# A change to a kernel

A Trainium2 kernel in Tile for eight cores. Each change is traced through the code before it is run; then its result is given, and at the end why.

## The inputs

From the reference program:

~~~python
kernel_name = 'mk_hybrid_d1_jaxref_r8_ea57d9'
~~~

The reference program's inputs, by name, type and shape, before any split over the cores:

~~~text
L0_attn_a_x: bfloat16 [4, 512, 128]
L0_attn_a_log_Lam_real: bfloat16 [64]
L0_attn_a_Lam_imag: bfloat16 [64]
L0_attn_a_B_real: bfloat16 [64, 128]
L0_attn_a_B_imag: bfloat16 [64, 128]
L0_attn_a_C_real: bfloat16 [128, 64]
L0_attn_a_C_imag: bfloat16 [128, 64]
L0_attn_a_D: bfloat16 [128]
L0_attn_a_log_dt: bfloat16 [1]
L0_attn_a_W_out: bfloat16 [128, 128]
L0_attn_a_b_out: bfloat16 [128]
L0_attn_b_Wq: bfloat16 [128, 1024]
L0_attn_b_Wk: bfloat16 [128, 1024]
L0_attn_b_Wv: bfloat16 [128, 1024]
L0_attn_b_Wo: bfloat16 [1024, 128]
L0_attn_b_rel_bias_table: bfloat16 [32, 16]
L0_ffn_router_w: bfloat16 [8, 128]
L0_ffn_w_gate: bfloat16 [8, 128, 256]
L0_ffn_w_up: bfloat16 [8, 128, 256]
L0_ffn_w_down: bfloat16 [8, 256, 128]
~~~

## The kernel

This version passes the check below. Lines that stand in the diff are not repeated here, as marked.

~~~python
import math
from concourse import mybir, bass
from concourse.masks import make_identity
from concourse.libnrt import get_dma_mask_from_physical, logical_to_physical_core_id, PhysicalAddress
F = mybir.dt.float32
B = mybir.dt.bfloat16
A = mybir.AluOpType
AF = mybir.ActivationFunctionType
Pool = mybir.EngineType.Pool
G = [list(range(8))]
MAGIC = 12582912.0
PI = "L0_attn_a_"
PB = "L0_attn_b_"
PF = "L0_ffn_"
def input_shard_spec():
    return {
        PI + "x": (("core_a", "core_b"), None, None),
        PB + "Wq": (None, "hbm"),
        PB + "Wk": (None, "hbm"),
        PB + "Wv": (None, "hbm"),
        PB + "Wo": ("hbm", None),
        PB + "rel_bias_table": (None, "hbm"),
    }
def rev(ap):
    d = [list(x) for x in ap.ap]
    st, n = d[-1]
    d[-1] = [-st, n]
    return bass.AP(tensor=ap.tensor, offset=ap.offset + st * (n - 1), ap=d)
def bucket_ranges():
    def bucket(rel):
        b = 16 if rel > 0 else 0
        rp = abs(rel)
        if rp < 8:
            return b + rp
        v = 8 + int(math.log(rp / 8.0) / math.log(16.0) * 8 + 1e-6)
        return b + min(v, 15)
    out = []
    rel = -255
    while rel <= 255:
        b = bucket(rel)
        e = rel
        while e + 1 <= 255 and bucket(e + 1) == b:
            e += 1
        out.append((rel, e, b))
# ... lines 45 to 53 stand in the diff
        tc.tile_pool(name="psS", bufs=2, space=bass.MemoryType.PSUM) as psS,
        tc.tile_pool(name="psO", bufs=2, space=bass.MemoryType.PSUM) as psO,
        tc.tile_pool(name="psM", bufs=2, space=bass.MemoryType.PSUM) as psM,
        tc.tile_pool(name="dr", bufs=1, space=bass.MemoryType.DRAM) as dr,
        nc.allow_non_contiguous_dma(reason="small parameter loads"),
    ):
        T = lambda shape, dt, name: sb.tile(shape, dt, name=name)
# ... lines 61 to 71 stand in the diff
        bc = T([128, 128], B, "bc")
        cc_ = T([128, 128], B, "cc_")
        wo_ = T([128, 128], B, "wo_")
# ... lines 75 to 105 stand in the diff
        wo = T([128, 4, 128], B, "wo")
        nc.sync.dma_start(out=wq[:], in_=w(PB + "Wq")[:, :])
        nc.sync.dma_start(out=wk[:], in_=w(PB + "Wk")[:, :])
        nc.sync.dma_start(out=wv[:], in_=w(PB + "Wv")[:, :])
        nc.sync.dma_start(out=wo[:], in_=w(PB + "Wo")[:, :].rearrange("(c p) d -> p c d", p=128))
        ident = T([128, 128], B, "ident")
# ... lines 112 to 418 stand in the diff
                    ti = (2 + i) if r & 1 else (1 - i)
                    send(arm, 0, fin[:, r // 2, ti, :], y[:, i, :], 2)
                if r == 0:
                    cc.wait_inc(cc.sems[2], 192, acquire=[fin[:]])
        of = outs[0][:, :, :].rearrange("b (t p) d -> p b t d", p=128)
        nc.sync.dma_start(out=of[0:64], in_=fin[0:64])
        nc.scalar.dma_start(out=of[64:128], in_=fin[64:128])
~~~

## The check

Each version is built for the chip and then run in the instruction-level simulator with its race detector on. The run must end, and the outputs must be finite and agree with the reference within bounds. A version can fail by a data race, a semaphore race, a deadlock, NaN or inf, wrong values, a read of memory that it has not written, or a refusal by the build. The simulator fills memory that was never written with NaN and refuses most reads of bytes that still belong to an earlier tile. Tile gives a tile its slot at its first write; tiles of one tag take their slots in the order in which the code first writes them, while other ready work may be reordered; a deadlock over slots is found when the kernel is built.

## Change 1, to the kernel above

~~~diff
--- before.py
+++ after.py
@@ -45,9 +45,13 @@
         rel = e + 1
     return out
 def kernel(tc, ins, outs):
+    with tc.manual_schedule():
+        emit(tc, ins, outs)
+def emit(tc, ins, outs):
     nc = tc.nc
     V, S, PE, GP = nc.vector, nc.scalar, nc.tensor, nc.gpsimd
     w = lambda k: ins[k]
+    TWO_PI = 2 * math.pi
     with (
         tc.tile_pool(name="sb", bufs=1) as sb,
         tc.tile_pool(name="rot", bufs=2) as rot,
@@ -61,11 +65,7 @@
         bigps = lambda shape, dt=F: psS.tile(shape, dt, name="big", tag="big")
         ops = lambda shape, dt=F: psO.tile(shape, dt, name="o", tag="o")
         mps = lambda shape, dt=F: psM.tile(shape, dt, name="m", tag="m")
-        pid = nc.partition_id()
-        half = pid & 1
-        off = [half + 1, half * 3]
         xs = T([128, 4, 128], B, "xs")
-        nc.sync.dma_start(out=xs[:], in_=w(PI + "x")[0].rearrange("(t p) d -> p t d", p=128))
         lamr = T([128, 1], B, "lamr")
         lami = T([128, 1], B, "lami")
         ldt = T([128, 1], B, "ldt")
@@ -75,31 +75,30 @@
         dd = T([128, 1], B, "dd")
         bo = T([1, 128], B, "bo")
         rw8 = T([8, 128], B, "rw8")
-        for k in range(2):
-            nc.scalar.dma_start(out=lami[64 * k:64 * k + 64, :], in_=w(PI + "Lam_imag")[:].unsqueeze(1))
-            nc.gpsimd.dma_start(out=lamr[64 * k:64 * k + 64, :], in_=w(PI + "log_Lam_real")[:].unsqueeze(1))
+        tabT = T([16, 32], B, "tabT")
+        ctab = T([16, 1], B, "ctab")
+        nc.sync.dma_start(out=xs[:], in_=w(PI + "x")[0].rearrange("(t p) d -> p t d", p=128))
         nc.scalar.dma_start(out=ldt[:], in_=w(PI + "log_dt")[:].unsqueeze(0).to_broadcast([128, 1]))
+        def dup(name):
+            a = w(PI + name)[:]
+            return bass.AP(tensor=a.tensor, offset=a.offset, ap=[[0, 2], [1, 64], [1, 1]])
+        nc.scalar.dma_start(out=lami[:], in_=dup("Lam_imag"))
+        S.preload_act_table(AF.Ln)
+        nc.gpsimd.dma_start(out=lamr[:], in_=dup("log_Lam_real"))
         nc.sync.dma_start(out=bc[0:64, :], in_=w(PI + "B_real")[:, :])
         nc.sync.dma_start(out=bc[64:128, :], in_=w(PI + "B_imag")[:, :])
+        nc.sync.dma_start(out=wo_[:], in_=w(PI + "W_out")[:, :])
         nc.sync.dma_start(out=cc_[:, 0:64], in_=w(PI + "C_real")[:, :])
         nc.sync.dma_start(out=cc_[:, 64:128], in_=w(PI + "C_imag")[:, :])
-        nc.sync.dma_start(out=wo_[:], in_=w(PI + "W_out")[:, :])
-        nc.scalar.dma_start(out=dd[:], in_=w(PI + "D")[:].unsqueeze(1))
-        nc.scalar.dma_start(out=bo[:], in_=w(PI + "b_out")[:].unsqueeze(0))
+        nc.sync.dma_start(out=dd[:], in_=w(PI + "D")[:].unsqueeze(1))
+        nc.sync.dma_start(out=bo[:], in_=w(PI + "b_out")[:].unsqueeze(0))
         nc.sync.dma_start(out=rw8[:], in_=w(PF + "router_w")[:, :])
-        tabT = T([16, 32], B, "tabT")
-        ctab = T([16, 1], B, "ctab")
-        tb = w(PB + "rel_bias_table")
-        for v in range(2):
-            nc.gpsimd.dma_start(out=tabT[8 * v:8 * v + 8, :], in_=tb[:, :].rearrange("b h -> h b"))
-            r = half * 16 + 15 if v == 0 else half * (-16) + 31
-            nc.gpsimd.dma_start(out=ctab[8 * v:8 * v + 8, :], in_=tb[bass.ds(r, 1), :].rearrange("b h -> h b"))
         wg = T([128, 8, 256], B, "wg")
         wu = T([128, 8, 256], B, "wu")
         wd = T([128, 8, 2, 128], B, "wd")
-        nc.scalar.dma_start(out=wg[:], in_=w(PF + "w_gate")[:, :, :].rearrange("e d h -> d e h"))
-        nc.scalar.dma_start(out=wu[:], in_=w(PF + "w_up")[:, :, :].rearrange("e d h -> d e h"))
-        nc.scalar.dma_start(out=wd[:], in_=w(PF + "w_down")[:, :, :].rearrange("e (p t) d -> p e t d", t=2))
+        nc.sync.dma_start(out=wg[:], in_=w(PF + "w_gate")[:, :, :].rearrange("e d h -> d e h"))
+        nc.sync.dma_start(out=wu[:], in_=w(PF + "w_up")[:, :, :].rearrange("e d h -> d e h"))
+        nc.sync.dma_start(out=wd[:], in_=w(PF + "w_down")[:, :, :].rearrange("e (p t) d -> p e t d", t=2))
         wq = T([128, 512], B, "wq")
         wk = T([128, 512], B, "wk")
         wv = T([128, 512], B, "wv")
@@ -112,307 +111,436 @@
         make_identity(nc, ident[:])
         it = T([128, 512], F, "it")
         GP.iota(it[:], [[1, 512]], base=0, channel_multiplier=0, allow_small_or_imprecise_dtypes=True)
-        econ = T([128, 1], F, "econ")
-        V.memset(econ[:], math.e)
+        tb = w(PB + "rel_bias_table")[:, :]
+        for v in range(2):
+            nc.gpsimd.dma_start(out=tabT[8 * v:8 * v + 8, :], in_=tb.rearrange("b h -> h b"))
+        nc.gpsimd.dma_start(out=ctab[:], in_=bass.AP(tensor=tb.tensor, offset=tb.offset + 15 * 8, ap=[[128, 2], [1, 8], [1, 1]]))
+        pid = nc.partition_id()
+        half = pid & 1
+        off = [half + 1, half * 3]
+        sgn = half * 2 - 1
+        ones1 = T([1, 128], B, "ones1")
+        V.memset(ones1[:], 1.0)
         nhalf = T([128, 4], F, "nhalf")
         V.memset(nhalf[:], -0.5)
-        sel = T([8, 8, 128], B, "sel")
-        GP.memset(sel[:], 1.0)
-        GP.affine_select(out=sel[:], in_=sel[:], pattern=[[1, 8], [0, 128]], compare_op=A.is_equal, fill=0.0, base=0, channel_multiplier=-1)
-        ones1 = T([1, 128], B, "ones1")
-        V.memset(ones1[:], 1.0)
-        S.preload_act_table(AF.Silu)
-        def ln_scale(src, n, nm):
-            st = T([128, n, 6], F, "st" + nm)
-            mv = T([128, n, 2], F, "mv" + nm)
-            rs = T([128, n], F, "rs" + nm)
-            for t in range(n):
-                V.bn_stats(st[:, t, :], src(t))
-                V.bn_aggr(mv[:, t, :], st[:, t, :])
-            ve = T([128, n], F, "ve" + nm)
-            V.tensor_scalar(ve[:], mv[:, :, 1], 1e-5, None, op0=A.add)
-            GP.tensor_tensor(rs[:], ve[:], nhalf[:, 0:n], op=A.pow)
-            return mv, rs
+        epsc = T([128, 1], F, "epsc")
+        V.memset(epsc[:], 1e-5)
+        hpi = T([128, 1], F, "hpi")
+        V.memset(hpi[:], math.pi / 2)
         dt = T([128, 1], F, "dt")
-        mg = T([128, 1], F, "mg")
+        ndt = T([128, 1], F, "ndt")
+        ea = T([128, 1], F, "ea")
         rho = T([128, 1], F, "rho")
         th = T([128, 1], F, "th")
         kk = T([128, 1], F, "kk")
         ft = T([128, 1], F, "ft")
-        GP.tensor_tensor(dt[:], econ[:], ldt[:], op=A.pow)
-        GP.tensor_tensor(mg[:], econ[:], lamr[:], op=A.pow)
-        V.tensor_scalar(mg[:], mg[:], dt[:], -1.0, op0=A.mult, op1=A.mult)
-        GP.tensor_tensor(rho[:], econ[:], mg[:], op=A.pow)
-        V.tensor_tensor(th[:], lami[:], dt[:], op=A.mult)
-        V.tensor_scalar(kk[:], th[:], 1.0 / (2 * math.pi), MAGIC, op0=A.mult, op1=A.add)
-        V.tensor_scalar(kk[:], kk[:], MAGIC, None, op0=A.subtract)
+        st1 = T([128, 4, 6], F, "st1")
+        mv1 = T([128, 4, 2], F, "mv1")
+        rs1 = T([128, 4], F, "rs1")
+        S.activation(dt[:], ldt[:], AF.Exp)
         c1 = 6.28125
         c2 = 0.0019350051879882812
-        c3 = 2 * math.pi - c1 - c2
-        for c in (c1, c2, c3):
-            V.scalar_tensor_tensor(th[:], kk[:], -c, th[:], op0=A.mult, op1=A.add)
-        V.tensor_scalar(ft[:], th[:], 1.0 / (2 * math.pi), None, op0=A.mult)
-        tabs = []
-        for nm, ph in (("sin", 0.0), ("cos", 0.25)):
-            g = T([128, 512], F, "g" + nm)
-            nr = T([128, 512], F, "n" + nm)
-            tab = T([128, 512], B, "t" + nm)
-            V.tensor_scalar(g[:], it[:], ft[:], ph, op0=A.mult, op1=A.add)
-            V.tensor_scalar(nr[:], g[:], MAGIC, MAGIC, op0=A.add, op1=A.subtract)
-            V.tensor_tensor(g[:], g[:], nr[:], op=A.subtract)
-            S.activation(tab[:], g[:], AF.Sin, scale=2 * math.pi * (1 - 1e-6))
-            tabs.append(tab)
-        sin, cos = tabs
+        c3 = TWO_PI - c1 - c2
+        V.tensor_tensor(th[:], lami[:], dt[:], op=A.mult)
+        V.bn_stats(st1[:, 0, :], xs[:, 0, :])
+        V.tensor_scalar(kk[:], th[:], 1.0 / TWO_PI, MAGIC, op0=A.mult, op1=A.add)
+        V.bn_stats(st1[:, 1, :], xs[:, 1, :])
+        V.tensor_scalar(kk[:], kk[:], MAGIC, None, op0=A.subtract)
+        V.bn_stats(st1[:, 2, :], xs[:, 2, :])
+        V.scalar_tensor_tensor(th[:], kk[:], -c1, th[:], op0=A.mult, op1=A.add)
+        V.bn_stats(st1[:, 3, :], xs[:, 3, :])
+        V.scalar_tensor_tensor(th[:], kk[:], -c2, th[:], op0=A.mult, op1=A.add)
+        V.bn_aggr(mv1[:, 0, :], st1[:, 0, :])
+        V.bn_aggr(mv1[:, 1, :], st1[:, 1, :])
+        V.scalar_tensor_tensor(th[:], kk[:], -c3, th[:], op0=A.mult, op1=A.add)
+        V.bn_aggr(mv1[:, 2, :], st1[:, 2, :])
+        V.bn_aggr(mv1[:, 3, :], st1[:, 3, :])
+        V.tensor_scalar(ft[:], th[:], 1.0 / TWO_PI, None, op0=A.mult)
+        V.tensor_scalar(ndt[:], dt[:], -1.0, None, op0=A.mult)
+        S.activation(ea[:], lamr[:], AF.Exp)
         bT = mps([128, 128], B)
         PE.transpose(bT[:], bc[:], ident[:])
+        S.activation(rs1[:], mv1[:, :, 1], AF.Ln, bias=epsc[:])
+        S.activation(rs1[:], rs1[:], AF.Exp, scale=-0.5)
+        S.activation(rho[:], ea[:], AF.Exp, scale=ndt[:])
+        nct = T([16, 1], F, "nct")
+        GP.tensor_scalar(nct[:], ctab[:], -1.0, None, op0=A.mult)
+        etab = T([16, 32], F, "etab")
+        S.activation(etab[:], tabT[:], AF.Exp, bias=nct[:])
         b1 = T([128, 128], B, "b1")
         b2 = T([128, 128], B, "b2")
-        V.tensor_scalar(b1[:], bT[:], dt[:], None, op0=A.mult)
-        V.tensor_copy(b2[:, 0:64], b1[:, 64:128])
-        V.tensor_scalar(b2[:, 64:128], b1[:, 0:64], -1.0, None, op0=A.mult)
+        S.activation(b1[:], bT[:], AF.Copy, scale=dt[:])
+        S.activation(b2[:, 0:64], bT[:, 64:128], AF.Copy, scale=dt[:])
+        S.activation(b2[:, 64:128], bT[:, 0:64], AF.Copy, scale=ndt[:])
+        S.preload_act_table(AF.Silu)
+        g = T([128, 512], F, "g")
+        nr = T([128, 512], F, "nr")
+        ph = T([128, 512], F, "ph")
+        pa_ = T([128, 512], F, "pa_")
+        sin = T([128, 512], B, "sin")
+        cos = T([128, 512], B, "cos")
+        V.tensor_scalar(g[:], it[:], ft[:], None, op0=A.mult)
+        V.tensor_scalar(nr[:], g[:], MAGIC, MAGIC, op0=A.add, op1=A.subtract)
+        V.tensor_tensor(ph[:], g[:], nr[:], op=A.subtract)
+        S.activation(sin[:], ph[:], AF.Sin, scale=TWO_PI * (1 - 1e-6))
+        xT = T([128, 512], B, "xT")
+        xtp = mps([128, 512], B)
+        xn1 = T([128, 4, 128], B, "xn1")
+        for t in range(4):
+            V.tensor_scalar(xn1[:, t, :], xs[:, t, :], mv1[:, t, 0:1], rs1[:, t:t + 1], op0=A.subtract, op1=A.mult)
+            PE.transpose(xtp[:, 128 * t:128 * t + 128], xn1[:, t, :], ident[:])
+        V.scalar_tensor_tensor(pa_[:], ph[:], -1.0, ph[:], op0=A.mult, op1=A.max)
+        V.tensor_copy(xT[:], xtp[:])
+        S.activation(cos[:], pa_[:], AF.Sin, scale=-TWO_PI * (1 - 1e-6), bias=hpi[:])
+        u = bigps([128, 2, 512])
+        PE.matmul(u[:, 1, :], b2[:], xT[:], start=True, stop=True)
+        PE.matmul(u[:, 0, :], b1[:], xT[:], start=True, stop=True)
+        woT = T([128, 128], B, "woT")
+        m3 = T([128, 128], B, "m3")
+        cA = T([128, 128], B, "cA")
+        cB = T([128, 128], B, "cB")
+        m12 = T([128, 2, 128], B, "m12")
+        rwT = T([128, 8], B, "rwT")
         wT = mps([128, 128], B)
         PE.transpose(wT[:], wo_[:], ident[:])
-        woT = T([128, 128], B, "woT")
         S.copy(woT[:], wT[:])
-        m3 = T([128, 128], B, "m3")
         ddf = T([128, 1], F, "ddf")
         GP.tensor_copy(ddf[:], dd[:])
-        GP.tensor_scalar(m3[:], woT[:], ddf[:], None, op0=A.mult)
-        cA = T([128, 128], B, "cA")
-        cB = T([128, 128], B, "cB")
         GP.tensor_copy(cA[:, 0:64], cc_[:, 0:64])
         GP.tensor_scalar(cA[:, 64:128], cc_[:, 64:128], -1.0, None, op0=A.mult)
-        GP.tensor_copy(cB[:, 0:64], cA[:, 64:128])
+        GP.tensor_scalar(cB[:, 0:64], cc_[:, 64:128], -1.0, None, op0=A.mult)
         GP.tensor_scalar(cB[:, 64:128], cc_[:, 0:64], -1.0, None, op0=A.mult)
-        m1 = T([128, 128], B, "m1")
-        m2 = T([128, 128], B, "m2")
+        S.activation(m3[:], wT[:], AF.Copy, scale=ddf[:])
         mp = mps([128, 2, 128])
         PE.matmul(mp[:, 0, :], cA[:], woT[:], start=True, stop=True)
         PE.matmul(mp[:, 1, :], cB[:], woT[:], start=True, stop=True)
-        S.copy(m1[:], mp[:, 0, :])
-        S.copy(m2[:], mp[:, 1, :])
+        S.copy(m12[:], mp[:])
         rwp = mps([128, 8], B)
         PE.transpose(rwp[:], rw8[:], ident[0:8, 0:8])
-        rwT = T([128, 8], B, "rwT")
         S.copy(rwT[:], rwp[:])
-        mv, rs = ln_scale(lambda t: xs[:, t, :], 4, "1")
-        xT = T([128, 512], B, "xT")
-        xtp = mps([128, 512], B)
-        for t in range(4):
-            xn = rot.tile([128, 128], B, name="xn")
-            V.tensor_scalar(xn[:], xs[:, t, :], mv[:, t, 0:1], rs[:, t:t + 1], op0=A.subtract, op1=A.mult)
-            PE.transpose(xtp[:, 128 * t:128 * t + 128], xn[:], ident[:])
-        V.tensor_copy(xT[:], xtp[:])
-        u = bigps([128, 2, 512])
-        PE.matmul(u[:, 0, :], b1[:], xT[:], start=True, stop=True)
-        PE.matmul(u[:, 1, :], b2[:], xT[:], start=True, stop=True)
-        ua = T([128, 512], F, "ua")
-        ub = T([128, 512], F, "ub")
+        xo = T([128, 2, 128], B, "xo")
+        for i in range(2):
+            GP.tensor_copy(xo[:, i, :], xT[:, bass.ds(off[i] * 128, 128)])
+        ua = T([128, 512], B, "ua")
+        ub = T([128, 512], B, "ub")
         z = T([128, 512], B, "z")
+        V.tensor_tensor(ub[:], u[:, 1, :], sin[:], op=A.mult)
         V.tensor_tensor(ua[:], u[:, 0, :], cos[:], op=A.mult)
-        V.tensor_tensor(ub[:], u[:, 1, :], sin[:], op=A.mult)
         V.tensor_tensor(ua[:], ua[:], ub[:], op=A.add)
         V.tensor_tensor_scan(z[:], rho[:, 0:1].to_broadcast([128, 512]), ua[:], 0.0, op0=A.mult, op1=A.add)
         x1 = T([128, 2, 128], F, "x1")
+        oo = [ops([128, 128]) for _ in range(2)]
+        zz = T([128, 2, 2, 128], B, "zz")
+        for i in range(2):
+            PE.matmul(oo[i][:], xo[:, i, :], m3[:], start=True, stop=False)
+            PE.matmul(oo[i][:], ones1[:], bo[:], start=False, stop=False)
         for i in range(2):
             sl = bass.ds(off[i] * 128, 128)
-            zc = rot.tile([128, 128], B, name="zc")
-            zs = rot.tile([128, 128], B, name="zs")
-            xo = rot.tile([128, 128], B, name="xo")
-            V.tensor_tensor(zc[:], cos[:, sl], z[:, sl], op=A.mult)
-            V.tensor_tensor(zs[:], sin[:, sl], z[:, sl], op=A.mult)
-            V.tensor_copy(xo[:], xT[:, sl])
-            o = ops([128, 128])
-            PE.matmul(o[:], zc[:], m1[:], start=True, stop=False)
-            PE.matmul(o[:], zs[:], m2[:], start=False, stop=False)
-            PE.matmul(o[:], xo[:], m3[:], start=False, stop=False)
-            PE.matmul(o[:], ones1[:], bo[:], start=False, stop=True)
-            V.tensor_tensor(x1[:, i, :].unsqueeze(1), o[:].unsqueeze(1), xs[:, bass.ds(off[i], 1), :], op=A.add)
-        def moe(xin, out, nm, out_dt):
-            mv, rs = ln_scale(lambda t: xin[:, t, :], 2, "m" + nm)
-            hi = T([128, 2, 128], B, "hi" + nm)
-            lo = T([128, 2, 128], B, "lo" + nm)
+            V.tensor_tensor(zz[:, i, 0, :], cos[:, sl], z[:, sl], op=A.mult)
+            V.tensor_tensor(zz[:, i, 1, :], sin[:, sl], z[:, sl], op=A.mult)
+            PE.matmul(oo[i][:], zz[:, i, 0, :], m12[:, 0, :], start=False, stop=False)
+            PE.matmul(oo[i][:], zz[:, i, 1, :], m12[:, 1, :], start=False, stop=True)
+        for i in range(2):
+            V.tensor_tensor(x1[:, i, :].unsqueeze(1), oo[i][:].unsqueeze(1), xs[:, bass.ds(off[i], 1), :], op=A.add)
+        sel = T([8, 8, 128], B, "sel")
+        GP.memset(sel[:], 1.0)
+        GP.affine_select(out=sel[:], in_=sel[:], pattern=[[1, 8], [0, 128]], compare_op=A.is_equal, fill=0.0, base=0, channel_multiplier=-1)
+        ebs = T([16, 3, 256], B, "ebs")
+        eb = T([16, 512], B, "eb")
+        tt = T([128, 2, 8, 3, 128], B, "tt")
+        ebd = dr.tile([2, 24, 256], B, name="ebd")
+        def rel_tables():
+            GP.memset(ebs[:], 0.0)
+            for lo_, hi_, b in bucket_ranges():
+                GP.tensor_copy(eb[:, 255 - hi_:255 - lo_ + 1], etab[:, b:b + 1].to_broadcast([16, hi_ - lo_ + 1]))
+            for ei, e in enumerate((-1, 0, 1)):
+                GP.tensor_copy(ebs[:, ei, 0:255], eb[:, bass.ds(sgn * (128 * e) + 128, 255)])
+            nc.sync.dma_start(out=ebd[:].rearrange("v (h e) r -> (v h) (e r)", e=3), in_=ebs[:].rearrange("p e r -> p (e r)"))
+            for p in range(2):
+                v = half if p == 0 else 1 - half
+                src = ebd[bass.ds(v, 1)]
+                ap = bass.AP(tensor=src.tensor, offset=src.offset, ap=[[1, 128], [256, 24], [1, 128]])
+                nc.sync.dma_start(out=tt[:, p].rearrange("k h e j -> k (h e) j"), in_=ap)
+        def ln_stats(xin, nm):
+            st = T([128, 2, 6], F, "st" + nm)
+            mv = T([128, 2, 2], F, "mv" + nm)
+            ve = T([128, 2], F, "ve" + nm)
+            rs = T([128, 2], F, "rs" + nm)
+            xc = T([128, 2, 128], F, "xc" + nm)
+            for i in range(2):
+                V.bn_stats(st[:, i, :], xin[:, i, :])
+            for i in range(2):
+                V.bn_aggr(mv[:, i, :], st[:, i, :])
+            V.tensor_scalar(ve[:], mv[:, :, 1], 1e-5, None, op0=A.add)
+            GP.tensor_tensor(rs[:], ve[:], nhalf[:, 0:2], op=A.pow)
+            for i in range(2):
+                V.tensor_scalar(xc[:, i, :], xin[:, i, :], mv[:, i, 0:1], None, op0=A.subtract)
+            return xc, rs
+        def moe(xin, out, nm, after_stats=None, before_b=None):
+            S.preload_act_table(AF.Silu)
+            xc, rs = ln_stats(xin, "m" + nm)
+            if after_stats:
+                after_stats()
+            hl = T([128, 2, 2, 128], B, "hl" + nm)
             tp = mps([128, 2, 2, 128], B)
             hT = T([128, 2, 2, 128], B, "hT" + nm)
             for i in range(2):
-                xf = rot.tile([128, 128], F, name="xf")
-                V.tensor_scalar(xf[:], xin[:, i, :], mv[:, i, 0:1], rs[:, i:i + 1], op0=A.subtract, op1=A.mult)
-                V.tensor_copy(hi[:, i, :], xf[:])
-                V.tensor_tensor(lo[:, i, :], xf[:], hi[:, i, :], op=A.subtract)
-                PE.transpose(tp[:, 0, i, :], hi[:, i, :], ident[:])
-                PE.transpose(tp[:, 1, i, :], lo[:, i, :], ident[:])
-            V.tensor_copy(hT[:], tp[:])
+                V.tensor_scalar(hl[:, 0, i, :], xc[:, i, :], rs[:, i:i + 1], None, op0=A.mult)
+            for i in range(2):
+                V.scalar_tensor_tensor(hl[:, 1, i, :], xc[:, i, :], rs[:, i:i + 1], hl[:, 0, i, :], op0=A.mult, op1=A.subtract)
+            for k in range(2):
+                for i in range(2):
+                    PE.transpose(tp[:, k, i, :], hl[:, k, i, :], ident[:])
+                S.copy(hT[:, k], tp[:, k])
+            xT_ = hT[:, 0].rearrange("p i t -> p (i t)")
+            G_, U_ = [None] * 4, [None] * 4
+            slu = T([128, 4, 2, 2, 256], B, "slu" + nm)
+            h = T([128, 4, 2, 2, 256], B, "h" + nm)
+            usb = T([128, 4, 2, 256], B, "usb" + nm)
+            xg = T([128, 8, 256], B, "xg" + nm)
+            def gate(j):
+                G_[j] = bigps([128, 2, 2, 256])
+                for e in range(2):
+                    for t in range(2):
+                        PE.matmul(G_[j][:, e, t, :], wg[:, 2 * j + e, t::2], xT_, start=True, stop=True)
+            def up(j):
+                U_[j] = bigps([128, 2, 2, 256])
+                for e in (1, 0):
+                    for t in range(2):
+                        PE.matmul(U_[j][:, e, t, :], wu[:, 2 * j + e, t::2], xg[:, 2 * j + e, :], start=True, stop=True)
+            acc = [ops([128, 128]) for _ in range(2)]
+            def down(j):
+                for e in range(2):
+                    for i in range(2):
+                        for t in range(2):
+                            PE.matmul(acc[i][:], h[:, j, e, t, 128 * i:128 * i + 128], wd[:, 2 * j + e, t, :],
+                                      start=(j == 0 and e == 0 and t == 0), stop=(j == 3 and e == 1 and t == 1))
+            gate(0)
             lg = mps([128, 2, 8])
             for i in range(2):
-                PE.matmul(lg[:, i, :], hT[:, 0, i, :], rwT[:], start=True, stop=False)
-                PE.matmul(lg[:, i, :], hT[:, 1, i, :], rwT[:], start=False, stop=True)
+                for k in range(2):
+                    PE.matmul(lg[:, i, :], hT[:, k, i, :], rwT[:], start=(k == 0), stop=(k == 1))
+            gate(1)
             sg = T([128, 2, 8], F, "sg" + nm)
             m8 = T([128, 2, 8], F, "m8" + nm)
             sm = T([128, 2, 8], F, "sm" + nm)
             sr = T([128, 2], F, "sr" + nm)
             ge = T([128, 2, 8], B, "ge" + nm)
             S.activation(sg[:], lg[:], AF.Tanh, scale=0.5)
-            V.tensor_scalar(sg[:], sg[:], 0.5, 0.5, op0=A.mult, op1=A.add)
+            for j in range(2):
+                S.activation(slu[:, j], G_[j][:], AF.Silu)
             for i in range(2):
                 V.max(m8[:, i, :], lg[:, i, :])
+            V.tensor_scalar(sg[:], sg[:], 1.0, None, op0=A.add)
+            for i in range(2):
                 V.scalar_tensor_tensor(sm[:, i, :], lg[:, i, :], m8[:, i, 1:2], sg[:, i, :], op0=A.is_ge, op1=A.mult, accum_out=sr[:, i:i + 1])
-            V.tensor_scalar(sr[:], sr[:], 1e-10, None, op0=A.add)
+            V.tensor_scalar(sr[:], sr[:], 2e-10, None, op0=A.add)
             V.reciprocal(sr[:], sr[:])
+            for i in range(2):
+                V.tensor_scalar(ge[:, i, :], sm[:, i, :], sr[:, i:i + 1], None, op0=A.mult)
+            gate(2)
+            S.activation(slu[:, 2], G_[2][:], AF.Silu)
             gp = mps([8, 2, 128], B)
             for i in range(2):
-                V.tensor_scalar(ge[:, i, :], sm[:, i, :], sr[:, i:i + 1], None, op0=A.mult)
                 PE.transpose(gp[:, i, :], ge[:, i, :], ident[:])
             geT = T([8, 256], B, "geT" + nm)
             V.tensor_copy(geT[:], gp[:].rearrange("e i t -> e (i t)"))
-            xg = T([128, 8, 256], B, "xg" + nm)
-            for q in range(2):
-                gb = bigps([128, 4, 256])
-                for e in range(4):
-                    PE.matmul(gb[:, e, :], sel[:, 4 * q + e, :], geT[:], start=True, stop=True)
-                V.tensor_tensor(xg[:, 4 * q:4 * q + 4, :], gb[:], hT[:, 0].rearrange("p i t -> p (i t)").unsqueeze(1).to_broadcast([128, 4, 256]), op=A.mult)
-            acc = [ops([128, 128]) for _ in range(2)]
-            xT_ = hT[:, 0].rearrange("p i t -> p (i t)")
-            for e in range(8):
-                gu = bigps([128, 2, 2, 256])
-                for t in range(2):
-                    PE.matmul(gu[:, 0, t, :], wg[:, e, t::2], xT_, start=True, stop=True)
-                for t in range(2):
-                    PE.matmul(gu[:, 1, t, :], wu[:, e, t::2], xg[:, e, :], start=True, stop=True)
-                sl_ = rot.tile([128, 2, 256], B, name="sl_")
-                h = rot.tile([128, 2, 256], B, name="h")
-                S.activation(sl_[:], gu[:, 0], AF.Silu)
-                V.tensor_tensor(h[:], gu[:, 1], sl_[:], op=A.mult)
-                for i in range(2):
-                    for t in range(2):
-                        PE.matmul(acc[i][:], h[:, t, 128 * i:128 * i + 128], wd[:, e, t, :], start=(e == 0 and t == 0), stop=(e == 7 and t == 1))
+            gate(3)
+            S.activation(slu[:, 3], G_[3][:], AF.Silu)
+            def chunk(j):
+                gb = mps([128, 2, 256])
+                for e in range(2):
+                    PE.matmul(gb[:, e, :], sel[:, 2 * j + e, :], geT[:], start=True, stop=True)
+                V.tensor_tensor(xg[:, 2 * j:2 * j + 2, :], gb[:], xT_.unsqueeze(1).to_broadcast([128, 2, 256]), op=A.mult)
+            def glue(j):
+                S.copy(usb[:, j], U_[j][:, 1])
+                eng = GP if j in (0, 1) else V
+                if eng is GP:
+                    GP.tensor_tensor(h[:, j, 1], usb[:, j], slu[:, j, 1], op=A.mult)
+                V.tensor_tensor(h[:, j, 0], U_[j][:, 0], slu[:, j, 0], op=A.mult)
+                if eng is V:
+                    V.tensor_tensor(h[:, j, 1], usb[:, j], slu[:, j, 1], op=A.mult)
+            chunk(0)
+            chunk(1)
+            up(0)
+            chunk(2)
+            glue(0)
+            up(1)
+            chunk(3)
+            glue(1)
+            up(2)
+            down(0)
+            glue(2)
+            up(3)
+            down(1)
+            glue(3)
+            down(2)
+            down(3)
             for i in range(2):
                 V.tensor_tensor(out[:, i, :], xin[:, i, :], acc[i][:], op=A.add)
-        ctf = T([16, 1], F, "ctf")
-        GP.tensor_copy(ctf[:], ctab[:])
-        tdf = T([16, 32], F, "tdf")
-        GP.tensor_scalar(tdf[:], tabT[:], ctf[:], None, op0=A.subtract)
-        etab = T([16, 32], F, "etab")
-        GP.tensor_tensor(etab[:], econ[0:16, 0:1].to_broadcast([16, 32]), tdf[:], op=A.pow)
-        eb = T([16, 512], B, "eb")
-        for lo_, hi_, b in bucket_ranges():
-            GP.tensor_copy(eb[:, 255 - hi_:255 - lo_ + 1], etab[:, b:b + 1].to_broadcast([16, hi_ - lo_ + 1]))
-        ebs = T([16, 3, 256], B, "ebs")
-        GP.memset(ebs[:], 0.0)
-        sgn = half * 2 - 1
-        for ei, e in enumerate((-1, 0, 1)):
-            V.tensor_copy(ebs[:, ei, 0:255], eb[:, bass.ds(sgn * (128 * e) + 128, 255)])
-        ebd = dr.tile([2, 24, 256], B, name="ebd")
-        nc.gpsimd.dma_start(out=ebd[:].rearrange("v (h e) r -> (v h) (e r)", e=3), in_=ebs[:].rearrange("p e r -> p (e r)"))
-        tt = T([128, 2, 8, 3, 128], B, "tt")
-        for p in range(2):
-            src = ebd[p]
-            ap = bass.AP(tensor=src.tensor, offset=src.offset, ap=[[1, 128], [256, 24], [1, 128]])
-            nc.sync.dma_start(out=tt[:, p].rearrange("k h e j -> k (h e) j"), in_=ap)
-        xr = T([128, 2, 128], B, "xr")
+        xsend = T([128, 2, 2, 128], B, "xsend")
+        xr = T([128, 2, 2, 128], B, "xr")
         prem = T([128, 2, 128], B, "prem")
         fin = T([128, 4, 4, 128], B, "fin")
-        GP.memset(fin[:], 0.0)
+        vv = T([128, 4, 8, 65], B, "vv")
         with tc.collective(replica_groups=G, shared_outs=[xr[:], prem[:], fin[:]], sems=3) as cc:
             def send(arm, dst_rank, o_, i_, sem):
                 r = arm.logical % 8
-                ph = logical_to_physical_core_id(arm.logical - r + dst_rank, arm.node_id_4)
-                pa = PhysicalAddress.from_phys(ph)
+                ph_ = logical_to_physical_core_id(arm.logical - r + dst_rank, arm.node_id_4)
+                pa = PhysicalAddress.from_phys(ph_)
                 cc.remote_dma(o_, i_, remote_sem=cc.sems[sem], pid=pa.pnc, routing_id=pa.rid,
-                              dma_engine_mask=get_dma_mask_from_physical(int(arm) % 128, ph))
+                              dma_engine_mask=get_dma_mask_from_physical(int(arm) % 128, ph_))
+            def bg():
+                rel_tables()
+                GP.memset(vv[:, :, :, 64:65], 1.0)
+                GP.memset(fin[:], 0.0)
             x2 = T([128, 2, 128], F, "x2")
-            moe(x1, x2, "a", F)
-            mv, rs = ln_scale(lambda t: x2[:, t, :], 2, "3")
-            xa = T([128, 2, 128], B, "xa")
+            moe(x1, x2, "a", after_stats=bg)
+            S.preload_act_table(AF.Exp)
+            xc, rs = ln_stats(x2, "3")
+            xn3 = T([128, 2, 128], B, "xn3")
             tp = mps([128, 2, 128], B)
             for i in range(2):
-                xn = rot.tile([128, 128], B, name="xn")
-                V.tensor_scalar(xn[:], x2[:, i, :], mv[:, i, 0:1], rs[:, i:i + 1], op0=A.subtract, op1=A.mult)
-                PE.transpose(tp[:, i, :], xn[:], ident[:])
-            V.tensor_copy(xa[:], tp[:])
+                V.tensor_scalar(xn3[:, i, :], xc[:, i, :], rs[:, i:i + 1], None, op0=A.mult)
+                PE.transpose(tp[:, i, :], xn3[:, i, :], ident[:])
+            S.copy(xsend[:, :, 0, :], tp[:])
+            V.tensor_copy(xsend[:, :, 1, :], rev(tp[:]))
             for arm in tc.SwitchCoreId([Pool], n=256):
                 for i in range(2):
-                    send(arm, (arm.logical % 8) ^ 1, xr[:, 1 - i, :], xa[:, i, :], 0)
+                    send(arm, (arm.logical % 8) ^ 1, xr[:, 1 - i], xsend[:, i], 0)
             cc.wait_inc(cc.sems[0], 32, acquire=[xr[:]])
-            src = [xr[:].rearrange("p i t -> p (i t)"), xa[:].rearrange("p i t -> p (i t)")]
-            xrv = T([128, 2, 128], B, "xrv")
-            xav = T([128, 2, 128], B, "xav")
-            V.tensor_copy(xav[:], rev(xa[:]))
-            V.tensor_copy(xrv[:], rev(xr[:]))
-            srv = [xrv, xav]
+            src = [xr, xsend]
             qT = T([128, 4, 512], B, "qT")
             kT = T([128, 4, 512], B, "kT")
-            vv = T([128, 4, 8, 65], B, "vv")
-            GP.memset(vv[:, :, :, 64:65], 1.0)
-            for s in (1, 0):
-                for wt, dst in ((wq, qT), (wk, kT)):
-                    pp = bigps([128, 4, 256])
-                    for c in range(4):
-                        PE.matmul(pp[:, c, :], wt[:, 128 * c:128 * c + 128], src[s] if wt is wq else srv[s][:].rearrange("p i t -> p (i t)"), start=True, stop=True)
-                    if wt is wq:
-                        V.tensor_copy(dst[:, :, 256 * s:256 * s + 256], pp[:])
-                    else:
-                        S.copy(dst[:, :, 256 * s:256 * s + 256], pp[:])
-                pp = bigps([128, 2, 512])
+            def proj_qk(wt, dst, s, which, cp, alloc):
+                for c2 in range(2):
+                    pp = alloc([128, 2, 256])
+                    for c in range(2):
+                        PE.matmul(pp[:, c, :], wt[:, 256 * c2 + 128 * c:256 * c2 + 128 * c + 128], src[s][:, :, which, :], start=True, stop=True)
+                    cp(dst[:, 2 * c2:2 * c2 + 2, 256 * s:256 * s + 256], pp[:])
+            def proj_v(s):
                 for i in range(2):
-                    PE.matmul(pp[:, i, :], srv[s][:, i, :], wv[:], start=True, stop=True)
-                V.tensor_copy(vv[:, 2 * s:2 * s + 2, :, 0:64], pp[:].rearrange("p i (h d) -> p i h d", d=64))
+                    pp = mps([128, 512])
+                    PE.matmul(pp[:], src[s][:, i, 1, :], wv[:], start=True, stop=True)
+                    V.tensor_copy(vv[:, 2 * s + i, :, 0:64], pp[:].rearrange("p (h d) -> p h d", d=64))
+            proj_qk(wq, qT, 1, 0, S.copy, mps)
+            proj_qk(wk, kT, 1, 1, V.tensor_copy, ops)
+            P = [[T([128, 2, 4, 256], B, "P%d%d" % (p, hp)) for hp in range(4)] for p in range(2)]
+            sp_ = {}
+            def scores(p, g_, hp):
+                sp = bigps([128, 2, 2, 256])
+                for k_ in range(2):
+                    ks = 2 * g_ + k_
+                    for a in range(2):
+                        PE.matmul(sp[:, a, k_, :], kT[64 * a:64 * a + 64, hp, 128 * ks:128 * ks + 128],
+                                  qT[64 * a:64 * a + 64, hp, 256 * p:256 * p + 256], start=True, stop=True)
+                S.activation(P[p][hp][:, :, 2 * g_:2 * g_ + 2, :], sp[:], AF.Exp)
+            def bias(p, g_, hp, eng):
+                for k_ in range(2):
+                    ks = 2 * g_ + k_
+                    qs = [q for q in (2 * p, 2 * p + 1) if abs(q - ks) <= 1]
+                    if not qs:
+                        continue
+                    n = len(qs) * 128
+                    c0 = (qs[0] - 2 * p) * 128
+                    e0 = (qs[0] - ks + 1) * 128
+                    tv = tt[:, p, 2 * hp:2 * hp + 2].rearrange("p h e j -> p h (e j)")[:, :, e0:e0 + n]
+                    pv = P[p][hp][:, :, ks, c0:c0 + n]
+                    eng.tensor_tensor(pv, pv, tv, op=A.mult)
+            oo = {}
+            ot = [T([128, 4, 256], B, "ot%d" % p) for p in range(2)]
+            def pv(p, hp):
+                if hp % 2 == 0:
+                    oo[p] = [ops([128, 4, 65]) for _ in range(2)]
+                for a in range(2):
+                    for qt in range(2):
+                        for ks in range(4):
+                            PE.matmul(oo[p][qt][:, 2 * (hp % 2) + a, :], P[p][hp][:, a, ks, 128 * qt:128 * qt + 128],
+                                      vv[:, ks, 2 * hp + a, :], start=(ks == 0), stop=(ks == 3))
+            on_ = {}
+            def norm(p, hg):
+                for qt in range(2):
+                    rc = rot.tile([128, 4], F, name="rc")
+                    on_[p, hg, qt] = on = T([128, 4, 64], B, "on%d%d%d" % (p, hg, qt))
+                    V.reciprocal(rc[:], oo[p][qt][:, :, 64])
+                    V.tensor_tensor(on[:], oo[p][qt][:, :, 0:64], rc[:].unsqueeze(2).to_broadcast([128, 4, 64]), op=A.mult)
+            def otr(p, hg):
+                tp = mps([128, 2, 2, 128], B)
+                for qt in range(2):
+                    for c in range(2):
+                        PE.transpose(tp[:, c, qt, :], on_[p, hg, qt][:].rearrange("p h d -> p (h d)")[:, 128 * c:128 * c + 128], ident[:])
+                V.tensor_copy(ot[p][:, 2 * hg:2 * hg + 2, :], tp[:].rearrange("p c q t -> p c (q t)"))
             part = T([128, 2, 128], B, "part")
             pown = T([128, 2, 128], F, "pown")
-            for p in range(2):
-                ot = T([128, 4, 256], B, "ot%d" % p)
-                for hg in range(2):
-                    oo = [ops([128, 4, 65]) for _ in range(2)]
-                    for hh in range(2):
-                        hp = 2 * hg + hh
-                        P = rot.tile([128, 2, 4, 256], B, name="P")
-                        for g in range(2):
-                            sp = bigps([128, 2, 2, 256])
-                            for kk_ in range(2):
-                                ks = 2 * g + kk_
-                                for a in range(2):
-                                    PE.matmul(sp[:, a, kk_, :], kT[64 * a:64 * a + 64, hp, 128 * ks:128 * ks + 128],
-                                              qT[64 * a:64 * a + 64, hp, 256 * p:256 * p + 256], start=True, stop=True)
-                            S.activation(P[:, :, 2 * g:2 * g + 2, :], sp[:], AF.Exp)
-                            for kk_ in range(2):
-                                ks = 2 * g + kk_
-                                qs = [q for q in (2 * p, 2 * p + 1) if abs(q - ks) <= 1]
-                                if not qs:
-                                    continue
-                                n = len(qs) * 128
-                                c0 = (qs[0] - 2 * p) * 128
-                                e0 = (qs[0] - ks + 1) * 128
-                                tv = tt[:, p, 2 * hp:2 * hp + 2].rearrange("p h e j -> p h (e j)")[:, :, e0:e0 + n]
-                                V.tensor_tensor(P[:, :, ks, c0:c0 + n], P[:, :, ks, c0:c0 + n], tv, op=A.mult)
-                        for a in range(2):
-                            for qt in range(2):
-                                for ks in range(4):
-                                    PE.matmul(oo[qt][:, 2 * hh + a, :], P[:, a, ks, 128 * qt:128 * qt + 128], vv[:, ks, 2 * hp + a, :], start=(ks == 0), stop=(ks == 3))
-                    for qt in range(2):
-                        rc = rot.tile([128, 4], F, name="rc")
-                        on = rot.tile([128, 4, 64], B, name="on")
-                        V.reciprocal(rc[:], oo[qt][:, :, 64])
-                        V.tensor_tensor(on[:], oo[qt][:, :, 0:64], rc[:].unsqueeze(2).to_broadcast([128, 4, 64]), op=A.mult)
-                        tp = mps([128, 2, 128], B)
-                        for c in range(2):
-                            PE.transpose(tp[:, c, :], on[:].rearrange("p h d -> p (h d)")[:, 128 * c:128 * c + 128], ident[:])
-                        V.tensor_copy(ot[:, 2 * hg:2 * hg + 2, 128 * qt:128 * qt + 128], tp[:])
+            def wproj(p):
+                fo = mps([128, 2, 128])
                 for i in range(2):
-                    fo = mps([128, 128])
                     for c in range(4):
-                        PE.matmul(fo[:], ot[:, c, 128 * i:128 * i + 128], wo[:, c, :], start=(c == 0), stop=(c == 3))
-                    if p == 0:
-                        V.tensor_copy(part[:, i, :], fo[:])
-                    else:
-                        V.tensor_tensor(pown[:, i, :], fo[:], x2[:, i, :], op=A.add)
+                        PE.matmul(fo[:, i, :], ot[p][:, c, 128 * i:128 * i + 128], wo[:, c, :], start=(c == 0), stop=(c == 3))
                 if p == 0:
-                    for arm in tc.SwitchCoreId([Pool], n=256):
-                        for i in range(2):
-                            send(arm, (arm.logical % 8) ^ 1, prem[:, 1 - i, :], part[:, i, :], 1)
+                    V.tensor_copy(part[:], fo[:])
+                else:
+                    V.tensor_tensor(pown[:], fo[:], x2[:], op=A.add)
+            scores(1, 1, 0)
+            scores(1, 1, 1)
+            proj_v(1)
+            proj_qk(wq, qT, 0, 0, V.tensor_copy, mps)
+            scores(1, 1, 2)
+            for hp in range(4):
+                bias(1, 1, hp, GP)
+            proj_qk(wk, kT, 0, 1, V.tensor_copy, mps)
+            scores(1, 1, 3)
+            scores(0, 1, 0)
+            proj_v(0)
+            scores(0, 1, 1)
+            bias(0, 1, 0, V)
+            scores(0, 1, 2)
+            bias(0, 1, 1, V)
+            scores(0, 1, 3)
+            bias(0, 1, 2, V)
+            scores(0, 0, 0)
+            bias(0, 1, 3, V)
+            scores(0, 0, 1)
+            bias(0, 0, 0, V)
+            scores(0, 0, 2)
+            pv(0, 0)
+            bias(0, 0, 1, V)
+            scores(0, 0, 3)
+            pv(0, 1)
+            bias(0, 0, 2, V)
+            norm(0, 0)
+            scores(1, 0, 0)
+            pv(0, 2)
+            otr(0, 0)
+            bias(0, 0, 3, V)
+            scores(1, 0, 1)
+            pv(0, 3)
+            bias(1, 0, 0, V)
+            norm(0, 1)
+            scores(1, 0, 2)
+            pv(1, 0)
+            otr(0, 1)
+            wproj(0)
+            for arm in tc.SwitchCoreId([Pool], n=256):
+                for i in range(2):
+                    send(arm, (arm.logical % 8) ^ 1, prem[:, 1 - i, :], part[:, i, :], 1)
+            bias(1, 0, 1, V)
+            scores(1, 0, 3)
+            pv(1, 1)
+            bias(1, 0, 2, V)
+            norm(1, 0)
+            pv(1, 2)
+            otr(1, 0)
+            bias(1, 0, 3, V)
+            pv(1, 3)
+            norm(1, 1)
+            otr(1, 1)
+            wproj(1)
             cc.wait_inc(cc.sems[1], 32, acquire=[prem[:]])
             x3 = T([128, 2, 128], F, "x3")
             V.tensor_tensor(x3[:], pown[:], prem[:], op=A.add)
             y = T([128, 2, 128], B, "y")
-            moe(x3, y, "b", B)
+            moe(x3, y, "b")
             for arm in tc.SwitchCoreId([Pool], n=256):
                 r = arm.logical % 8
                 for i in range(2):
~~~

### Trace

1. Hunks in order.
- `manual_schedule` wraps `emit`, so program order now fixes each engine's stream.
- The `pid` lines move below the loads. `xs`, `dd`, `bo`, `wg`, `wu`, `wd` load on sync, and `lami`, `lamr`, `ctab` come through hand-built APs.
- `dt`, `ea`, `rho`, `rs1`, `etab` become ScalarE Exp/Ln. `cos` uses `pa_` and `hpi`. `ua`, `ub` become bf16.
- `m1`, `m2` merge into `m12`. `xo` becomes a GpSimd copy.
- `rel_tables` builds `ebs`, `ebd`, `tt`.
- `moe` is split into gate, chunk, up, glue and down stages over tags `big`, `m`, `o`.
- `xr`, `xsend` carry a forward and a reversed copy.
- `GP.memset(fin[:], 0.0)` moves from before `tc.collective` into `bg`.
- Attention is unrolled into `scores`, `bias`, `pv`, `norm`, `otr`, `wproj`.

2. Loads. `dup` reads 2 x 64 x 1 = 128 elements into a [128, 1] tile, entries 0..63 twice, as the removed loop did. `ctab` starts at 15*8 and steps 128 = 16 rows of 8, so it holds row 15 for v=0 and row 31 for v=1. The old rows were `half*16+15` and `half*(-16)+31`. Does dropping `half` swap the tables? The read uses `v = half if p == 0 else 1 - half`: half=0 gives p=0 row 15, and half=1 gives p=0 row 31, as before. Whether `src.offset` keeps the register part of `bass.ds(v, 1)` is builder behaviour not printed.

3. Scalar setup. `rho = exp(ndt * ea)` equals exp(-dt*exp(lamr)). `rs1` = exp(-0.5*ln(var+eps)). `cos` = sin(pi/2 - 2pi|ph|), with |ph| at most 0.5, so the argument stays within [-pi/2, pi/2]. `b2[:, 0:64]` is bT[:, 64:128]*dt and the other half uses `ndt`, which matches the removed copies. `epsc`, `hpi`, `ndt`, `nct` are each written before use.

4. Early PSUM. Tag `m`, two slots: bT, xtp, wT, mp, rwp. wT takes bT's slot after b1 and b2 read it; mp takes xtp's after `V.tensor_copy(xT[:], xtp[:])`; rwp takes wT's after woT and m3. All those readers stand earlier, so no slot cycle forms. `u` spans two banks: VectorE reads u[:, 1] while TensorE may write u[:, 0], which is the other bank. The two `oo` tiles have a bank each, so the open groups for i=0 and i=1 do not clear each other's bits; the Trainium skill's PSUM page limits that clearing to one bank and the written quadrants.

5. `moe` slots. Tag `big`: G0, G1, G2, G3, U0, U1, U2, U3. G2 needs Silu of G0, issued before `gate(2)`; U0 needs Silu of G2, issued before `up(0)`; U2 needs `glue(0)`, and U3 needs `glue(1)`, both issued before. Tag `m`: tp, lg, gp, then four gb. gp waits for the hT copies, gb0 for the last `sm`, gb1 for geT, gb2 for the xg product of gb0. No wait points forward. `acc` tiles wait for the x1 additions or the last `norm`.

6. `glue` bank use. `U_[j]` is [2, 2, 256] fp32, so e steps 512 floats = 2 KiB. ScalarE reads e=1 and VectorE e=0, in different banks. GpSimd multiplies `usb` and `slu`, both SBUF, so the ban on GpSimd touching PSUM holds. In tp, hT copies for k=0 and transposes for k=1 share a bank, and so do the Tanh and `V.max` reads of lg; dependencies are kept per bank within a tensor, which orders those pairs.

7. Gating. sg is tanh+1, twice the sigmoid. The sum then gets 2e-10, so the ratio is the old one. `chunk(0)`, `chunk(1)` precede `up(0)`, and `chunk(3)` precedes `up(3)`, so every `xg` slice is written first.

8. Relative tables. The ranges -255..255 fill eb columns 0..510. Slices start at 0, 128 or 256 and are 255 long, ending at most at 510. ebs is zeroed first, and tt's source reaches 127+127 = 254. No unwritten byte is read.

9. Exchange. Each `send` moves `xsend[:, i]` to `xr[:, 1 - i]`, two transfers of 16, and the wait is 32. Index 1 holds the reversed copy used for k and v; q takes index 0. Semaphores 1 and 2 keep their old counts and separate roles.

10. Attention order. `pv(0, 0)` needs vv for all four ks, from `proj_v(1)` and `proj_v(0)`, and `bias(0, 1, 0)`, `bias(0, 0, 0)`; all stand above it. `pv(0, 3)` follows `bias(0, 0, 3)`, `pv(1, 0)` follows `bias(1, 0, 0)`, and `pv(1, 3)` follows `bias(1, 0, 3)`. The ks loop completes each column group before the next starts in its bank. `norm(0, 0)` precedes `pv(0, 2)`, which takes new `o` tiles, and `norm(0, 1)` precedes `pv(1, 0)`. No tile is held past its successor's need.

11. Space. `P` is 8 x 4096 B = 32 KiB. Each `moe` keeps about 28 KiB, so 56 KiB. tt is 12 KiB, the weights about 16 KiB, and the remaining large tiles bring the total to roughly 175 KiB, below 208 KiB.

12. `fin`. The removed order was `GP.memset(fin[:], 0.0)` and then `with tc.collective(... shared_outs=[xr[:], prem[:], fin[:]] ...)`. Now the collective opens first and the memset runs in `bg`, called inside `moe(x1, x2, "a", after_stats=bg)`. The printed tail has every rank do `send(arm, 0, fin[:, r // 2, ti, :], y[:, i, :], 2)` into rank 0. Is rank 0's memset ordered before rank 5's write?

13. Tracing rank 5: its waits are `cc.wait_inc(cc.sems[0], 32...)` and `cc.wait_inc(cc.sems[1], 32...)`, fed by `(arm.logical % 8) ^ 1`, rank 4 only. Rank 0 exchanges only with rank 1. Nothing from rank 0 after its memset reaches ranks 2 to 7. A readiness exchange at collective entry would cover the old memset, but this one follows entry. Rank 0's `wait_inc(cc.sems[2], 192...)` orders the later read, not the memset. For rank 1 the send on semaphore 0 comes after the memset in GpSimd's program, so it may be ordered; for the other six no printed line does it.

14. Effect on values. The memset lies in the first `moe`, and the sends follow the second, so on a usual schedule the zeroes land long before y arrives. The fault would appear as unordered accesses rather than as altered numbers. If the collective delays its readiness signal until after local writes of `shared_outs`, the pair would be ordered; no printed line shows that.

15. Weighing. Slots, banks, counts and indices close on printed lines. The open place is rank 0's memset of `fin` against the remote writes from ranks 2 to 7, unordered on every schedule if readiness is given at entry. The hand-built APs are a lesser doubt. The likeliest first failure is a reported data race on `fin`, with a pass remaining quite possible.

Verdict before the run: it fails with a data race (chance of passing: 46 in 100).

### Result

The version read memory that it had not written, or went out of bounds.

~~~text
concourse.bass_interp.WorkerFailure: Worker process crashed during simulation: 1 (exit code 1), 2 (exit code 1)
Worker 1 raised RuntimeError: Attempt to read data for sbuf tensor P13_1079 (id: 108) accessed memory that's uninitialized
(The other workers' errors are in this exception's `raised`, and on stderr.)
~~~

## Trying a fix

The message names `P13_1079`, the tile `P[1][3]` that the name "P%d%d" gives for p=1, hp=3; 1079 is a name suffix, 108 the tensor id. Its first writer is the Exp in `scores(1, 1, 3)`, which fills ks 2 and 3. Change 1's loop `for hp in range(4): bias(1, 1, hp, GP)` stands after `scores(1, 1, 2)` only, so its last pass multiplies `P[1][3]` at ks=2, columns 0:256, in place before that Exp is issued. Program order makes this a read before the first write, with no dependency to wait on. A repair must put this one bias after `scores(1, 1, 3)` and before `pv(1, 3)`. Moving only that call keeps the other three early and the score order unchanged. Every other printed `bias` follows its `scores`.

~~~diff
--- before.py
+++ after.py
@@ -487,8 +487,9 @@
             proj_qk(wq, qT, 0, 0, V.tensor_copy, mps)
             scores(1, 1, 2)
-            for hp in range(4):
+            for hp in range(3):
                 bias(1, 1, hp, GP)
             proj_qk(wk, kT, 0, 1, V.tensor_copy, mps)
             scores(1, 1, 3)
+            bias(1, 1, 3, GP)
             scores(0, 1, 0)
             proj_v(0)
~~~

Each bias now multiplies columns that its own Exp has written, and the ks 2 and 3 factors of `P[1][3]` are applied once, well before `pv(1, 3)`. No tile, semaphore count or space is added. The remaining risk is a fault that the crash hid: rank 0's `GP.memset(fin[:], 0.0)` inside the collective may be unordered against the remote writes from ranks 2 to 7. That doubt keeps the chance moderate. Chance of passing: 66 in 100.

The patched version failed with a data race.

~~~text
concourse.bass_interp.WorkerRaceCondition: Worker process crashed during simulation: 1 (exit code 1)
Worker 1 raised bass_rust.RaceCondition: Multi-core race on fin_308: prior op issued by core 0, current op issued by core 2 (detected on core 0)
WRITE(fin_308) without proper synchronization with prior op WRITE(fin_308) which is core 0 Pool instruction #60, but this WRITE is only synchronized with core 0 Pool instructions through #21.
Prior Instruction I-367 :  PL Memset wait:S[DMAHOSTGEN0_88]>=16 out=[dt.bfloat16@fin_308_set:[[2048, 128], [1, 2048]]] mode=Const constant=0  update:S[Pool_88]++1 layer=timed_kernel
[cut]
~~~

### A second try, on top of the first

The `P13` read is gone; a second fault that it hid now shows, the one that steps 12 to 15 of the trace left open. The message pairs core 2's remote WRITE of `fin_308` with core 0's WRITE, Pool instruction #60, shown as I-367, a Memset of 2048 bf16 elements: `GP.memset(fin[:], 0.0)` in `bg`. The writer is ordered only after core 0's Pool instructions through #21. Change 1 moved the memset from before `with tc.collective(...)` into the first `moe`, likely past the readiness that peers wait for. Core 2 later exchanges only with core 3, so nothing else carries the memset's completion to it. The repair here puts the zeroing before readiness, as the old place did. A wait on core 0 alone could not hold its peers. The rest of the message is cut.

~~~diff
--- before.py
+++ after.py
@@ -383,4 +383,5 @@
         prem = T([128, 2, 128], B, "prem")
         fin = T([128, 4, 4, 128], B, "fin")
+        GP.memset(fin[:], 0.0)
         vv = T([128, 4, 8, 65], B, "vv")
         with tc.collective(replica_groups=G, shared_outs=[xr[:], prem[:], fin[:]], sems=3) as cc:
@@ -394,5 +395,4 @@
                 rel_tables()
                 GP.memset(vv[:, :, :, 64:65], 1.0)
-                GP.memset(fin[:], 0.0)
             x2 = T([128, 2, 128], F, "x2")
             moe(x1, x2, "a", after_stats=bg)
~~~

The memset again precedes the collective that shares `fin`, the order of the passing kernel, so readiness covers it for all seven peers. `xr` and `prem` have no local writes, so the same slip has no other place. Space and semaphore counts stay as they were, and Pool only runs one memset earlier. What remains is an unseen race or a value error behind this one, such as the offset in the hand-built `tt` source. Chance of passing: 85 in 100.

The patched version passed the check.

The run confirms both moves together: no read before a write and no race is left in the simulator; the patched version was not run on a chip. The first try's run bears out its hunk alone. The patch cures both faults. It gives up the early GpSimd bias of `P[1][3]` and the zeroing of `fin` behind `rel_tables`. `V.memset` before the collective is another place by the code.

## Why change 1 failed

The rule for the tile is in the simulator's message: an elementwise product's read of uninitialized SBUF is refused. Dependencies follow code order, so a later Exp never becomes the producer. Before the change, each pass of the loop put the Exp ahead of its own bias products.

By the code a chip would be harmed (not run). The product of stale bytes is overwritten by the later Exp, so head pair 3 loses its relative bias for p=1, g_=1 and values are wrong.

The second rule, from the race report: a local write to a shared output must be ordered against the peers' remote writes. A memset that stands before the collective opens has that order.

The trace in hindsight. Step 10 went wrong. It checked that `vv` and the biases come before `pv`, for instance "`pv(1, 3)` follows `bias(1, 0, 3)`", but never that each `bias(p, g_, hp, ...)` follows its own `scores(p, g_, hp)`. `bias` reads its output operand, so it is a consumer as well as a writer. Running the grouped loop to its last trip would have shown it.

Steps 12 to 15 were right about `fin`: once the first fault was gone, the run reported the race that they predicted. The verdict named a real fault, but not the first to stop the run. Step 15's "Slots, banks, counts and indices close" left out first-write order. The recounted tile sizes and slot rotations of steps 4, 5 and 11 hold.

To carry over. When a change unrolls a loop into hand-ordered calls, pair every in-place consumer with its own producer by all its indices, running grouped loops to their last trip, before checking the later readers. Keep local writes to a collective's shared outputs before the collective opens unless a printed signal or wait orders them against every remote writer.
